# A change to a kernel

A Trainium2 kernel in raw Bass. Each change is traced through the code before it is run; then its result is given, and at the end why.

## The inputs

From the reference program:

~~~python
kernel_name = 'mk_early_fusion_d4_tok_img1024_r4_4bd99d'
~~~

The reference program's inputs, by name, type and shape:

~~~text
x: float32 [32, 3, 96, 96]
txt: float32 [32, 77, 256]
L0_tok_W: float32 [256, 768]
L0_tok_b: float32 [256]
L0_attn_Wq: float32 [256, 256]
L0_attn_bq: float32 [256]
L0_attn_Wk: float32 [256, 256]
L0_attn_bk: float32 [256]
L0_attn_Wv: float32 [256, 256]
L0_attn_bv: float32 [256]
L0_attn_Wo: float32 [256, 256]
L0_attn_bo: float32 [256]
L0_ffn_router_w: float32 [256, 16]
L0_ffn_router_b: float32 [16]
L0_ffn_w_gate: float32 [16, 256, 352]
L0_ffn_w_up: float32 [16, 256, 352]
L0_ffn_w_down: float32 [16, 352, 256]
L0_ffn_sw_gate: float32 [256, 352]
L0_ffn_sw_up: float32 [256, 352]
L0_ffn_sw_down: float32 [352, 256]
L1_attn_f_in_w: float32 [1024, 256]
L1_attn_f_conv_w: float32 [512, 4]
L1_attn_f_conv_b: float32 [512]
L1_attn_f_xproj_w: float32 [48, 512]
L1_attn_f_dt_w: float32 [512, 16]
L1_attn_f_dt_b: float32 [512]
L1_attn_f_A_log: float32 [512, 16]
L1_attn_f_D: float32 [512]
L1_attn_f_out_w: float32 [256, 512]
L1_attn_b_in_w: float32 [1024, 256]
L1_attn_b_conv_w: float32 [512, 4]
L1_attn_b_conv_b: float32 [512]
L1_attn_b_xproj_w: float32 [48, 512]
L1_attn_b_dt_w: float32 [512, 16]
L1_attn_b_dt_b: float32 [512]
L1_attn_b_A_log: float32 [512, 16]
L1_attn_b_D: float32 [512]
L1_attn_b_out_w: float32 [256, 512]
L1_ffn_fast_b: float32 [16, 16]
L1_ffn_w_fc: float32 [1024, 256]
L1_ffn_w_proj: float32 [256, 1024]
L1_ffn_u: float32 [1024, 16]
L1_ffn_v: float32 [16, 256]
L1_ffn_gate: float32 []
L2_attn_W_Q: float32 [256, 256]
L2_attn_W_K: float32 [256, 256]
L2_attn_W_V: float32 [256, 256]
L2_ffn_Wr: float32 [256, 8]
L2_ffn_br: float32 [8]
L2_ffn_W1: float32 [8, 256, 1024]
L2_ffn_b1: float32 [8, 1024]
L2_ffn_W2: float32 [8, 1024, 256]
L2_ffn_b2: float32 [8, 256]
L3_attn_time_decay: float32 [256]
L3_attn_time_first: float32 [256]
L3_attn_w_tk: float32 [256, 256]
L3_attn_w_tv: float32 [256, 256]
L3_attn_w_tr: float32 [256, 256]
L3_attn_w_ck: float32 [256, 1024]
L3_attn_w_cv: float32 [1024, 256]
L3_attn_w_cr: float32 [256, 256]
L3_attn_ln1_g: float32 [256]
L3_attn_ln1_b: float32 [256]
L3_attn_ln2_g: float32 [256]
L3_attn_ln2_b: float32 [256]
L3_attn_mix_k: float32 [1, 1, 256]
L3_attn_mix_v: float32 [1, 1, 256]
L3_attn_mix_r: float32 [1, 1, 256]
L3_attn_cmix_k: float32 [1, 1, 256]
L3_attn_cmix_r: float32 [1, 1, 256]
L3_ffn_w_q: float32 [2048, 256]
L3_ffn_keys: float32 [8, 64, 2, 128]
L3_ffn_expert_down: float32 [4096, 256]
L3_ffn_expert_up: float32 [4096, 256]
L3_ffn_norm_w: float32 [256]
~~~

## The kernel

This version passes the check below. Parts that the changes do not touch are left out, as marked.

~~~python
from contextlib import ExitStack
import numpy as np
import concourse.bass as bass
from concourse import mybir
F32 = mybir.dt.float32
BF16 = mybir.dt.bfloat16
U32 = mybir.dt.uint32
I32 = mybir.dt.int32
ALU = mybir.AluOpType
ACT = mybir.ActivationFunctionType
AX = mybir.AxisListType
P = 128
# ... lines 13 to 16 left out
N = IMG + TXT
T = B * N
D = 256
DK = D // P
GB = 4
GT = GB * N
GROUPS = B // GB
# ... lines 24 to 59 left out
class Norm:
    def __init__(self, st, mean_ps, var_ps, name="ln", width=GT):
# ... lines 62 to 71 left out
        self.log_ready = st.sem(f"{name}_log_ready")
        self.rstd_ready = st.sem(f"{name}_rstd_ready")
        self.ready = st.sem(f"{name}_ready")
    def tensor_mean(self, nc, pe, ones, x):
        for k in range(DK):
            mm = nc.tensor.matmul(self.mean_ps[:, 0:self.width], ones[:, :], x(k), start=(k == 0), stop=(k == DK - 1))
        mm.then_inc(self.mean_ready, 1)
    def tensor_var(self, nc, pe, ones):
        pe.wait_ge(self.square_ready, 1)
        for k in range(DK):
            mm = nc.tensor.matmul(self.var_ps[:, 0:self.width], ones[:, :], self.square[:, k, :],
# ... lines 83 to 88 left out
    def scalar_root(self, nc, act, eps_col):
        act.wait_ge(self.var_ready, 1)
        nc.scalar.activation(self.log_var[:, :], self.var_ps[:, 0:self.width], ACT.Ln, bias=eps_col[:, 0:1])\
            .then_inc(self.log_ready, 1)
        act.wait_ge(self.log_ready, 1)
# ... lines 94 to 97 left out
    def vector_centre(self, nc, dve, x_all):
        dve.wait_ge(self.mean_ready, 1)
        nc.vector.tensor_tensor(self.centred[:, :, :], x_all,
                                self.mean_ps[:, 0:self.width].unsqueeze(1).to_broadcast([P, DK, self.width]),
                                ALU.subtract).then_inc(self.centred_ready, 1)
    def vector_scale(self, nc, dve):
        dve.wait_ge(self.rstd_ready, 1)
        dve.wait_ge(self.centred_ready, 1)
        nc.vector.tensor_tensor(self.out[:, :, :], self.centred[:, :, :],
                                self.rstd[:, :].unsqueeze(1).to_broadcast([P, DK, self.width]),
                                ALU.mult).then_inc(self.ready, 1)
def constants(nc, c):
    with Stage(nc, "const") as st:
        zero_done, done = st.sem("zero"), st.sem("done")
        with nc.Block() as block:
            @block.gpsimd
            def _(pool):
                nc.gpsimd.memset(c["ones"][:, :], 1.0 / D).then_inc(done, 1)
                nc.gpsimd.memset(c["eps"][:, :], LN_EPS).then_inc(done, 1)
                nc.gpsimd.memset(c["ident"][:, :], 0.0).then_inc(zero_done, 1)
                pool.wait_ge(zero_done, 1)
                nc.gpsimd.affine_select(out=c["ident"][:, :], in_=c["ident"][:, :], compare_op=ALU.not_equal, fill=1.0,
                                        base=0, pattern=[[-1, P]], channel_multiplier=1).then_inc(done, 1)
                pool.wait_ge(done, 3)
        st.clear()
def tok(nc, h, c, h_text, patches, w_t, bias):
    KB = patches.shape[1]
    CB = 8
    with Stage(nc, "tok") as st:
        px = st.sbuf("px", [P, KB, B * IMG])
        w = st.sbuf("w", [P, KB, D])
        b = st.sbuf("b", [P, DK])
        ps = [st.psum(f"ps{i}") for i in range(8)]
        text_in, w_in, mm_done, tok_done = (st.sem(x) for x in ("text_in", "w_in", "mm_done", "tok_done"))
        px_in = [st.sem(f"px_in{i}") for i in range(B // CB)]
        with nc.Block() as block:
            @block.sync
            def _(sp):
                sp.dma_start(w[:, :, :], w_t).then_inc(w_in, 16)
                sp.dma_start(b[:, :], bias).then_inc(w_in, 16)
                for i in range(B // CB):
                    sp.dma_start(px[:, :, i * CB * IMG:(i + 1) * CB * IMG], patches[:, :, i * CB * IMG:(i + 1) * CB * IMG])\
                        .then_inc(px_in[i], 16)
            @block.tensor
            def _(pe):
                pe.wait_ge(w_in, 32)
                for i in range(B // CB):
                    pe.wait_ge(px_in[i], 16)
                    for m in range(DK):
                        for k in range(KB):
                            mm = nc.tensor.matmul(ps[2 * i + m][:, 0:CB * IMG], w[:, k, m * P:(m + 1) * P],
                                                  px[:, k, i * CB * IMG:(i + 1) * CB * IMG], start=(k == 0), stop=(k == KB - 1))
                        mm.then_inc(mm_done, 1)
            @block.scalar
            def _(act):
                act.dma_start(h[:, :, :], h_text).then_inc(text_in, 16)
                nc.scalar.preload_act_table_set(EXP_LN)
                act.wait_ge(text_in, 16)
                act.wait_ge(w_in, 32)
                for i in range(B // CB):
                    for m in range(DK):
                        act.wait_ge(mm_done, 2 * i + m + 1)
                        dst = h[:, m, :].rearrange("p (b n) -> p b n", n=N)[:, i * CB:(i + 1) * CB, 0:IMG]
                        nc.scalar.activation(dst, ps[2 * i + m][:, 0:CB * IMG].rearrange("p (b n) -> p b n", n=IMG),
                                             ACT.Identity, bias=b[:, m:m + 1]).then_inc(tok_done, 1)
        st.clear()
def l0_attn(nc, h, c, wq, wq_rot, wk, wk_rot, wv, wo, biases, cos, sin, even):
    H, HD = 16, 16
    UNITS = GB * 4
    with Stage(nc, "at0") as st:
        W = {x: st.sbuf(x, [P, DK, D]) for x in ("wq", "wqr", "wk", "wkr", "wv", "wo")}
        bs = st.sbuf("bs", [P, 6, DK])
        cs = st.sbuf("cos", [P, DK, N])
# ... lines 171 to 177 stand in the diff
        q = st.sbuf("q", [P, DK, GT])
# ... lines 179 to 185 stand in the diff
        mx = st.sbuf("mx", [N, UNITS, 4])
        sm = st.sbuf("sm", [N, UNITS, 4])
        rs = st.sbuf("rs", [N, UNITS, 4])
        ctxT = st.sbuf("ctxT", [P, DK, GT])
        (w_in, ones_set, proj_done, a_done, b_done, q_done, k_done, kpar_done, v_mm, v_done, s_done, mx_done, low_done,
         ex_done, sm_done, rs_done, pn_done, t_done, exT_done, av_done, ctx_done, o_done, res_done) = (
            st.sem(x) for x in ("w_in", "ones_set", "proj_done", "a_done", "b_done", "q_done", "k_done", "kpar_done", "v_mm",
                                "v_done", "s_done", "mx_done", "low_done", "ex_done", "sm_done", "rs_done", "pn_done", "t_done",
                                "exT_done", "av_done", "ctx_done", "o_done", "res_done"))
        with nc.Block() as block:
            @block.sync
            def _(sp):
                for x, src in (("wq", wq), ("wqr", wq_rot), ("wk", wk), ("wkr", wk_rot), ("wv", wv), ("wo", wo)):
                    sp.dma_start(W[x][:, :, :], src.rearrange("(k p) n -> p k n", p=P)).then_inc(w_in, 16)
                sp.dma_start(bs[:, :, :], biases).then_inc(w_in, 16)
                sp.dma_start(cs[:, :, :], cos).then_inc(w_in, 16)
                sp.dma_start(sn[:, :, :], sin).then_inc(w_in, 16)
                sp.dma_start(ev[:, :], even).then_inc(w_in, 16)
                sp.wait_ge(w_in, 160)
            @block.gpsimd
            def _(pool):
                nc.gpsimd.memset(v[:, :, :, :, :, :], 0.0).then_inc(ones_set, 1)
            @block.scalar
# ... lines 209 to 215 stand in the diff
            with nc.Block(no_gpsimd_drain=True) as block:
                @block.tensor
                def _(pe):
                    norm.tensor_mean(nc, pe, c["ones"], lambda k: h[:, k, front])
                    norm.tensor_var(nc, pe, c["ones"])
                @block.scalar
                def _(act):
                    norm.scalar(nc, act, c["eps"])
                @block.vector
# ... lines 225 to 231 stand in the diff
                def _(pe):
                    for i, x in enumerate(("wq", "wqr", "wk", "wkr")):
                        for m in range(DK):
                            for k in range(DK):
                                mm = nc.tensor.matmul(ps[2 * i + m][:, 0:GT], W[x][:, k, m * P:(m + 1) * P],
                                                      norm.out[:, k, :], start=(k == 0), stop=(k == DK - 1))
                            mm.then_inc(proj_done, 1)
                    for b in range(GB):
                        if b % 2 == 0:
                            pe.wait_ge(b_done if b else a_done, 2)
                        bank = ps[2 * (b // 2)]
                        for k in range(DK):
                            mm = nc.tensor.matmul(bank[0:N, (b % 2) * D:(b % 2 + 1) * D], norm.out[:, k, b * N:(b + 1) * N],
# ... lines 245 to 294 stand in the diff
                            if m == 0:
                                pe.wait_ge(ctx_done, k + 1)
                            mm = nc.tensor.matmul(ps[m][:, 0:GT], W["wo"][:, k, m * P:(m + 1) * P], ctxT[:, k, :],
                                                  start=(k == 0), stop=(k == DK - 1))
                        mm.then_inc(o_done, 1)
                @block.scalar
                def _(act):
                    for b in range(0, GB, 2):
                        act.wait_ge(v_mm, b // 2 + 1)
                        for odd in range(2):
# ... lines 305 to 322 stand in the diff
                            nc.scalar.activation(norm.square[:, :, :], norm.centred[:, :, :], ACT.Square)\
                                .then_inc(norm.square_ready, 1)
# ... lines 325 to 331 stand in the diff
                def _(pool):
                    for u in range(UNITS):
                        pool.wait_ge(rs_done, u + 1)
                        e = ex[:, u % NE, :].rearrange("p (j n) -> p j n", n=N)
                        nc.gpsimd.tensor_tensor(e, e, rs[:, u, :].unsqueeze(2).to_broadcast([N, 4, N]), ALU.mult).then_inc(pn_done, 1)
                @block.vector
                def _(dve):
                    def table(t, m):
                        return t[:, m, :].unsqueeze(1).to_broadcast([P, GB, N])
                    def rows(ap):
                        return ap.rearrange("p (b n) -> p b n", n=N)
                    for i in range(2):
                        for m in range(DK):
                            j = 2 * i + m
                            dve.wait_ge(proj_done, 4 * i + m + 1)
                            nc.vector.scalar_tensor_tensor(out=rows(rot_a[:, j, :]), in0=rows(ps[4 * i + m][:, 0:GT]),
                                                           scalar=bs[:, 2 * i, m:m + 1], in1=table(cs, m),
                                                           op0=ALU.add, op1=ALU.mult).then_inc(a_done, 1)
                        for m in range(DK):
                            j = 2 * i + m
                            dve.wait_ge(proj_done, 4 * i + 2 + m + 1)
                            nc.vector.scalar_tensor_tensor(out=rows(rot_b[:, j, :]), in0=rows(ps[4 * i + 2 + m][:, 0:GT]),
                                                           scalar=bs[:, 2 * i + 1, m:m + 1], in1=table(sn, m),
                                                           op0=ALU.add, op1=ALU.mult).then_inc(b_done, 1)
                        for m in range(DK):
                            j = 2 * i + m
                            dve.wait_ge(b_done, j + 1)
                            dve.wait_ge(a_done, j + 1)
                            dst, done = ((q, q_done), (kk, k_done))[i]
                            nc.vector.tensor_tensor(dst[:, m, :], rot_a[:, j, :], rot_b[:, j, :], ALU.add).then_inc(done, 1)
                    dve.wait_ge(k_done, 2)
                    for par in range(2):
                        for m in range(DK):
# ... lines 365 to 371 stand in the diff
                        if u >= NE:
                            dve.wait_ge(ex_done, u - NE + 1)
                        nc.vector.tensor_tensor(low[:, u % NE, :].rearrange("p (j n) -> p j n", n=N), s,
                                                mx[:, u, :].unsqueeze(2).to_broadcast([N, 4, N]), ALU.subtract)\
                            .then_inc(low_done, 1)
                    def total(u):
                        dve.wait_ge(ex_done, u + 1)
                        nc.vector.tensor_reduce(sm[:, u, :], ex[:, u % NE, :].rearrange("p (j n) -> p j n", n=N), AX.X, ALU.add)\
                            .then_inc(sm_done, 1)
                        dve.wait_ge(sm_done, u + 1)
                        nc.vector.reciprocal(rs[:, u, :], sm[:, u, :]).then_inc(rs_done, 1)
                    for u in range(UNITS + 1):
                        if u < UNITS:
                            shift(u)
                        if u >= 1:
                            total(u - 1)
                        if front is not None and u == CENTRE:
                            norm.vector_centre(nc, dve, h[:, :, front])
                        if front is not None and u == SCALE:
                            norm.vector_scale(nc, dve)
                    for m in range(DK):
                        dve.wait_ge(o_done, m + 1)
                        nc.vector.scalar_tensor_tensor(out=h[:, m, back], in0=ps[m][:, 0:GT],
                                                       scalar=bs[:, 5, m:m + 1], in1=h[:, m, back],
                                                       op0=ALU.add, op1=ALU.add).then_inc(res_done, 1)
            st.clear()
        prepare(group_cols(0))
        with nc.Fori(0, GROUPS - 1) as g:
            step(group_cols(g + 1), group_cols(g))
        step(None, group_cols(GROUPS - 1))
def l2_attn(nc, h, c, wq, wk, wv):
    MASKED = -1e30
    with Stage(nc, "at2") as st:
        W = {x: st.sbuf(x, [P, DK, D]) for x in ("wq", "wk", "wv")}
        mask = st.sbuf("mask", [N, N])
        ps = [st.psum(f"ps{i}") for i in range(8)]
        S_BANK, N_BANK, Q_BANK, V_BANK = 0, 1, (2, 3, 4, 5), (6, 7)
        norm = Norm(st, ps[N_BANK], ps[N_BANK])
        q = st.sbuf("q", [P, DK, GT])
        kk = st.sbuf("k", [P, DK, GT])
        v = st.sbuf("v", [N, GB, D])
        sc = st.sbuf("sc", [N, GB, N])
        low = st.sbuf("low", [N, GB, N])
        ex = st.sbuf("ex", [N, GB, N])
        pr = st.sbuf("pr", [N, GB, N])
        prT = st.sbuf("prT", [N, GB, N])
        mx, sm, rs = (st.sbuf(x, [N, GB]) for x in ("mx", "sm", "rs"))
        (w_in, zero, masked, proj_done, qk_done, v_mm, v_done, s_done, sc_done, mx_done, low_done, ex_done, sm_done, rs_done,
         pr_done, t_done, prT_done, o_done, res_done) = (
            st.sem(x) for x in ("w_in", "zero", "masked", "proj_done", "qk_done", "v_mm", "v_done", "s_done", "sc_done",
                                "mx_done", "low_done", "ex_done", "sm_done", "rs_done", "pr_done", "t_done", "prT_done",
                                "o_done", "res_done"))
        with nc.Block() as block:
            @block.sync
            def _(sp):
                for x, src in (("wq", wq), ("wk", wk), ("wv", wv)):
                    sp.dma_start(W[x][:, :, :], src.rearrange("(k p) n -> p k n", p=P)).then_inc(w_in, 16)
                sp.wait_ge(w_in, 48)
            @block.gpsimd
            def _(pool):
                nc.gpsimd.memset(mask[:, :], 0.0).then_inc(zero, 1)
                pool.wait_ge(zero, 1)
                nc.gpsimd.affine_select(out=mask[:, :], in_=mask[:, :], compare_op=ALU.is_ge, fill=MASKED,
                                        base=0, pattern=[[-1, N]], channel_multiplier=1).then_inc(masked, 1)
            @block.scalar
            def _(act):
                nc.scalar.preload_act_table_set(EXP_LN)
        st.clear()
        def step(front, back):
            with nc.Block(no_gpsimd_drain=True) as block:
                @block.tensor
                def _(pe):
                    if front is not None:
                        norm.tensor_mean(nc, pe, c["ones"], lambda k: h[:, k, front])
                    if back is not None:
                        for b in range(GB):
                            for k in range(DK):
                                mm = nc.tensor.matmul(ps[S_BANK][0:N, b * N:(b + 1) * N], q[:, k, b * N:(b + 1) * N],
                                                      kk[:, k, b * N:(b + 1) * N], start=(k == 0), stop=(k == DK - 1))
                        mm.then_inc(s_done, 1)
                    if front is not None:
                        norm.tensor_var(nc, pe, c["ones"])
# ... lines 454 to 460 left out
                    if back is not None:
                        pe.wait_ge(pr_done, 1)
                        for b in range(GB):
                            mm = nc.tensor.transpose(ps[S_BANK][0:N, b * N:(b + 1) * N], pr[:, b, :], c["ident"][0:N, 0:N])
                        mm.then_inc(t_done, 1)
# ... lines 466 to 483 left out
                def _(act):
# ... lines 485 to 488 left out
                    if back is not None:
                        act.wait_ge(low_done, 1)
                        nc.scalar.activation(ex[:, :, :], low[:, :, :], ACT.Exp).then_inc(ex_done, 1)
                    if front is not None:
                        if back is not None:
                            act.wait_ge(s_done, 1)
                        for i in range(4):
                            act.wait_ge(proj_done, i + 1)
                            dst = (q, kk)[i // 2]
                            nc.scalar.activation(dst[:, i % 2, :], ps[Q_BANK[i]][:, 0:GT], ACT.Copy).then_inc(qk_done, 1)
                    if back is not None:
                        act.wait_ge(t_done, 1)
                        nc.scalar.activation(prT[:, :, :], ps[S_BANK][0:N, 0:GT].rearrange("p (b n) -> p b n", n=N), ACT.Copy)\
                            .then_inc(prT_done, 1)
                    if front is not None:
                        if back is not None:
                            act.wait_ge(o_done, DK)
                        for b in range(0, GB, 2):
                            act.wait_ge(v_mm, b // 2 + 1)
                            nc.scalar.activation(v[:, b:b + 2, :], ps[V_BANK[b // 2]][0:N, :].rearrange("p (b d) -> p b d", b=2),
                                                 ACT.Copy).then_inc(v_done, 1)
                @block.vector
                def _(dve):
                    if front is not None:
                        norm.vector_centre(nc, dve, h[:, :, front])
                    if back is not None:
                        dve.wait_ge(s_done, 1)
                        nc.vector.scalar_tensor_tensor(out=sc[:, :, :], in0=ps[S_BANK][0:N, 0:GT].rearrange("p (b n) -> p b n", n=N),
# ... lines 517 to 521 left out
                        nc.vector.tensor_tensor(low[:, :, :], sc[:, :, :], mx[:, :].unsqueeze(2).to_broadcast([N, GB, N]),
                                                ALU.subtract).then_inc(low_done, 1)
# ... lines 524 to 541 left out
def moe(nc, h, c, router_w, router_b, gate_up, down, slots_in, slots_out):
# ... lines 543 to 545 left out
    FB = [(f, min(P, F - f)) for f in range(0, F, P)]
# ... lines 547 to 552 left out
    with Stage(nc, "moe") as st:
        ps = [st.psum(f"ps{i}") for i in range(8)]
# ... lines 555 to 561 left out
        with Stage(nc, "rt") as sr:
# ... lines 563 to 570 left out
            with Stage(nc, "rn") as sn:
# ... lines 572 to 595 left out
                def route(front, back, row):
                    with nc.Block(no_gpsimd_drain=True) as block:
                        @block.tensor
                        def _(pe):
                            if front is not None:
                                norm.tensor_mean(nc, pe, c["ones"], lambda k: h[:, k, front])
# ... lines 602 to 613 left out
                            if front is not None:
                                norm.tensor_var(nc, pe, c["ones"])
                        @block.scalar
                        def _(act):
                            if back is not None:
                                nc.scalar.activation(normed[:, :, back], norm.out[:, :, :], ACT.Copy).then_inc(kept, 1)
                            if front is not None:
                                norm.scalar(nc, act, c["eps"])
                            if back is not None:
                                for i in range(GB // 2):
                                    act.wait_ge(turned, i + 1)
                                    nc.scalar.activation(token_rows[0:N, bass.ds(row + 2 * i, 2), :],
                                                         ps[3 + i][0:N, :].rearrange("p (b d) -> p b d", b=2), ACT.Copy)\
# ... lines 627 to 646 left out
            with Stage(nc, "ch") as sc:
# ... lines 648 to 662 left out
                UNITS = [(g, f) for g in range(GROUPS) for f in range(len(FB))]
                with nc.Block() as block:
# ... lines 665 to 687 left out
                    def _(act):
                        act.wait_ge(step, 2)
                        nc.scalar.activation(ex[:, :, :], shifted[:, :, :], ACT.Exp).then_inc(counted, 1)
                        for u, (g, f) in enumerate(UNITS):
# ... lines 692 to 697 left out
                    def _(pe):
# ... lines 699 to 704 left out
                        for u, (g, f) in enumerate(UNITS):
# ... lines 706 to 715 left out
                    def _(dve):
# ... lines 717 to 768 left out
                        for u, (g, f) in enumerate(UNITS):
# ... lines 770 to 782 left out
        with Stage(nc, "xp") as sx:
# ... lines 784 to 796 left out
            O_BANK = (7, 5, 7)
# ... lines 798 to 809 left out
            with nc.Fori(0, E // EI) as g:
                with nc.Block(no_gpsimd_drain=True) as block:
# ... lines 812 to 828 left out
                    def _(pe):
                        def turn(i):
                            if i:
                                pe.wait_ge(landed[i % 2], 64 * ((i + 1) // 2))
                                pe.wait_ge(xT_done, 3 * i)
                            for t in range(NT):
                                for k in range(DK):
                                    r = TILES[t][1]
                                    dst = ps[k][:, t * P:(t + 1) * P] if t < FULL else ps[2][:, k * LAST:(k + 1) * LAST]
                                    mm = nc.tensor.transpose(dst, rows_in[i % 2][0:r, t, k * P:(k + 1) * P], c["ident"][0:r, 0:r])
                            mm.then_inc(turned, 1)
                        turn(0)
                        for i in range(EI):
# ... lines 842 to 859 left out
                            if i + 1 < EI:
                                turn(i + 1)
# ... lines 862 to 872 left out
                    def _(act):
                        for i in range(EI):
                            act.wait_ge(turned, i + 1)
                            for k in range(DK):
                                nc.scalar.activation(xT[i % 2][:, k, 0:FULL * P], ps[k][:, :], ACT.Copy).then_inc(xT_done, 1)
                            nc.scalar.activation(xT[i % 2][:, :, FULL * P:C], ps[2][:, 0:DK * LAST].rearrange("p (k r) -> p k r", k=DK),
                                                 ACT.Copy).then_inc(xT_done, 1)
# ... lines 880 to 905 left out
        with Stage(nc, "sh") as ss:
# ... lines 907 to 916 left out
            with nc.Fori(0, GROUPS) as g:
                with nc.Block(no_gpsimd_drain=True) as block:
# ... lines 919 to 930 left out
                    def _(pe):
                        for m in range(DK):
                            for f, (f0, fn) in enumerate(FB):
                                nc.tensor.matmul(ps[6 + m][:, 0:GT], shared_dn[0:fn, f, m * P:(m + 1) * P],
                                                 shared_hid[0:fn, f, group_cols(g)], start=(f == 0), stop=False, skip_group_check=True)
                        for b in range(GB):
                            pe.wait_ge(mixed_done, b + 1)
                            for m in range(DK):
                                mm = nc.tensor.matmul(ps[6 + m][:, b * N:(b + 1) * N], mixed[:, b, m * P:(m + 1) * P],
                                                      c["ident"][0:N, 0:N], start=False, stop=(b == GB - 1), skip_group_check=True)
# ... lines 941 to 964 left out
def mamba(nc, h, c, params):
    INNER = params[0]["in_t"].shape[1] // 2
    IB = INNER // P
    S = params[0]["a_log"].shape[2]
# ... lines 969 to 977 left out
    with Stage(nc, "ssm_late") as sl, Stage(nc, "ssm") as st:
# ... lines 979 to 989 left out
        ps = [st.psum(f"ps{i}") for i in range(8)]
        Y_BANK, B_BANK, C_BANK, X_BANK, Z_BANK = ps[0:2], ps[2:4], ps[4:6], ps[6], ps[7]
        norm = Norm(st, X_BANK, X_BANK)
# ... lines 993 to 1065 left out
        MEAN, CENTRE, SQUARE, VAR, RSTD, SCALE = -1, 1, 4, 4, 9, 10
# ... lines 1067 to 1080 left out
        def half(d, rec, front, norm_in, out_cols):
            f = 1 - d
            with nc.Block(no_gpsimd_drain=True) as block:
# ... lines 1084 to 1088 left out
                def _(pe):
# ... lines 1090 to 1094 left out
                    def spread_c(q):
                        if q >= 2:
                            pe.wait_ge(s["hc_done"], JS * (q - 1))
                        nc.tensor.matmul(C_BANK[q % 2][:, 0:GT], pick[:, S + q % S, :], parts[d][:, :], start=True, stop=True)\
                            .then_inc(s["c_mm"], 1)
                    def beside(i):
                        if norm_in is not None and i == MEAN:
                            norm.tensor_mean(nc, pe, c["ones"], lambda k: h[:, k, norm_in])
                        if norm_in is not None and i == VAR:
                            norm.tensor_var(nc, pe, c["ones"])
# ... lines 1105 to 1114 left out
                        if i in X_MM:
# ... lines 1116 to 1118 left out
                            elif norm_in is not None:
# ... lines 1120 to 1124 left out
                        if i in Z_MM:
# ... lines 1126 to 1128 left out
                            elif out_cols is not None:
# ... lines 1130 to 1141 left out
                        if i in DT_MM:
# ... lines 1143 to 1146 left out
                            elif m == 1:
# ... lines 1148 to 1175 left out
                def _(act):
                    def input_row(q):
# ... lines 1178 to 1181 left out
                        nc.scalar.activation(bc[:, q % CB, :], B_BANK[q % 2][:, 0:GT], ACT.Copy).then_inc(s["bc_done"], 1)
                    def beside(i):
                        if norm_in is not None and i == SQUARE:
# ... lines 1185 to 1187 left out
                        if norm_in is not None and i == RSTD:
                            act.wait_ge(norm.var_ready, 1)
                            nc.scalar.activation(norm.log_var[:, :], norm.var_ps[:, 0:GT], ACT.Ln, bias=c["eps"][:, 0:1])\
                                .then_inc(norm.log_ready, 1)
                            act.wait_ge(norm.log_ready, 1)
# ... lines 1193 to 1201 left out
                        if i in Z_RAW:
                            m = Z_RAW.index(i)
                            act.wait_ge(s["z_mm"], m + 1)
                            nc.scalar.activation(z[f][:, m, :], Z_BANK[:, 0:GT], ACT.Copy).then_inc(s["z_raw"], 1)
# ... lines 1206 to 1215 left out
                        if i == HI:
                            act.wait_ge(s["xp_done"], 1)
                            nc.scalar.activation(dt_in[0:R, :], X_BANK[DT0:DT0 + R, 0:GT], ACT.Copy).then_inc(s["dt_in_done"], 1)
                            nc.scalar.activation(parts[f][:, :], X_BANK[0:DT0, 0:GT], ACT.Copy).then_inc(s["hi_done"], 1)
                        if i == MID:
                            act.wait_ge(s["rest_done"], 1)
                            nc.scalar.activation(parts[f][0:2 * BC, :], rest[0:2 * BC, :], ACT.Copy).then_inc(s["mid_done"], 1)
# ... lines 1223 to 1269 left out
                def _(dve):
# ... lines 1271 to 1287 left out
                    def output_term(i):
# ... lines 1289 to 1293 left out
                        nc.vector.tensor_tensor(hc[:, i % NB, :], hs[:, i % NB, :], C_BANK[q % 2][:, 0:GT], ALU.mult)\
# ... lines 1295 to 1302 left out
                    def beside(i):
                        if norm_in is not None and i == CENTRE:
# ... lines 1305 to 1308 left out
                        if norm_in is not None and i == SCALE:
# ... lines 1310 to 1376 left out
def l1_ffn(nc, h, c, w_fc, w_proj, u_t, v, fast_b, gate):
    HID, RANK = w_fc.shape[0], v.shape[0]
    HB = HID // P
    with Stage(nc, "l1f") as st:
        ps = [st.psum(f"ps{i}") for i in range(8)]
        wfcT = st.sbuf("wfcT", [P, DK, HID])
        wprojT = st.sbuf("wprojT", [P, HB, D])
        with Stage(nc, "l1w") as sw:
# ... lines 1385 to 1396 left out
            with nc.Block() as block:
# ... lines 1398 to 1438 left out
                def _(act):
                    nc.scalar.preload_act_table_set(EXP_LN)
                    act.wait_ge(loaded, 96)
                    for j in range(2):
                        act.wait_ge(low_mm, j + 1)
                        nc.scalar.activation(low[:, j * 512:(j + 1) * 512], ps[j][0:RANK, :], ACT.Copy, scale=gt[:, 0:1])\
                            .then_inc(low_ready, 1)
                    for i in range(HB + DK * HB // 4):
                        act.wait_ge(turned, i + 1)
                        bank = ps[2 + i % 6]
                        if i < HB:
                            dst = wfcT[:, i // 4, (i % 4) * 256:(i % 4) * 256 + 256]
                            nc.scalar.activation(dst, bank[:, 0:256], ACT.Copy).then_inc(copied, 1)
                        else:
                            m = i - HB
                            nc.scalar.activation(wprojT[:, 2 * m:2 * m + 2, :].rearrange("p a d -> p (a d)"),
                                                 bank[:, :], ACT.Copy).then_inc(copied, 1)
# ... lines 1456 to 1483 left out
        norm = Norm(st, ps[0], ps[1])
# ... lines 1485 to 1488 left out
        def step(front, back):
            with nc.Block(no_gpsimd_drain=True) as block:
                @block.tensor
                def _(pe):
# ... lines 1493 to 1501 left out
                    if front is not None:
                        norm.tensor_mean(nc, pe, c["ones"], lambda k: h[:, k, front])
                    for m in range(4):
                        up(m)
                    if front is not None:
                        norm.tensor_var(nc, pe, c["ones"])
# ... lines 1508 to 1553 left out
def l2_ffn(nc, h, c, wr, br, w1, b1, w2, b2, row_expert):
# ... lines 1555 to 1557 left out
    with Stage(nc, "ex2") as st:
        ps = [st.psum(f"ps{i}") for i in range(8)]
        normed = st.sbuf("normed", [P, DK, T])
        means = st.sbuf("means", [P, DK, B])
        with Stage(nc, "rt2") as sr:
# ... lines 1563 to 1565 left out
            with nc.Fori(0, GROUPS // NW) as g:
                with nc.Block(no_gpsimd_drain=True) as block:
                    @block.tensor
                    def _(pe):
                        for i, norm in enumerate(norms):
                            norm.tensor_mean(nc, pe, c["ones"], lambda k: h[:, k, group_cols(g * NW + i)])
                        for norm in norms:
                            norm.tensor_var(nc, pe, c["ones"])
                    @block.scalar
                    def _(act):
# ... lines 1576 to 1582 left out
                        for i, norm in enumerate(norms):
                            act.wait_ge(norm.ready, 1)
                            nc.scalar.activation(normed[:, :, group_cols(g * NW + i)], norm.out[:, :, :], ACT.Copy).then_inc(kept, 1)
# ... lines 1586 to 1657 left out
        with nc.Fori(0, GROUPS) as g:
            with nc.Block(no_gpsimd_drain=True) as block:
# ... lines 1660 to 1692 left out
                def _(act):
                    nc.scalar.activation(x_in[:, :, :], normed[:, :, group_cols(g)], ACT.Copy).then_inc(x_done, 1)
# ... lines 1695 to 1715 left out
def rwkv(nc, h, c, wk, wv, wr, ck, cv, cr, cols):
# ... lines 1717 to 1721 left out
    with Stage(nc, "rw_late") as sl, Stage(nc, "rw") as st:
# ... lines 1723 to 1729 left out
        ps = [st.psum(f"ps{i}") for i in range(8)]
        norms = [Norm(st, ps[0], ps[0], f"ln{i}") for i in range(3)]
        T_BANK = ((1, 2), (3, 1), (2, 3))
        C_BANK, O_BANK = (4, 5), (6, 7)
# ... lines 1734 to 1752 left out
        names = ("loaded", "set", "rested", "h1_done", "back_done", "mix_done", "k_mm", "v_mm", "r_mm", "k_done", "v_done",
                 "M_done", "d1_done", "d2_done", "a_done", "s_done", "ln_done", "pp_done", "dl_done", "min_done", "e_done",
# ... lines 1755 to 1791 left out
        def step(front, back_cols):
            with nc.Block(no_gpsimd_drain=True) as block:
# ... lines 1794 to 1798 left out
                def _(pe):
                    def hidden(m):
# ... lines 1801 to 1804 left out
                        for k in range(DK):
                            mm = nc.tensor.matmul(ps[C_BANK[m % 2]][:, 0:GT], w_ck[:, k, m * P:(m + 1) * P], mixed[:, 3, k, :],
# ... lines 1807 to 1826 left out
                    def project(i, x, done):
                        pe.wait_ge(s["mix_done"], DK * (i + 1))
                        for m in range(DK):
# ... lines 1830 to 1833 left out
                            for k in range(DK):
                                mm = nc.tensor.matmul(ps[T_BANK[i][m]][:, 0:GT], W[x][:, k, m * P:(m + 1) * P],
                                                      mixed[:, i, k, :], start=(k == 0), stop=(k == DK - 1))
                            mm.then_inc(done, 1)
                    if front is not None:
                        norms[0].tensor_mean(nc, pe, c["ones"], lambda k: h[:, k, front])
                    channel_gate()
                    if front is not None:
                        norms[0].tensor_var(nc, pe, c["ones"])
                    hidden(0)
                    hidden(1)
                    if front is not None:
                        pe.wait_ge(norms[0].ready, 1)
                        norms[1].tensor_mean(nc, pe, c["ones"], lambda k: norms[0].out[:, k, :])
                    hidden(2)
                    hidden(3)
                    if front is not None:
                        norms[1].tensor_var(nc, pe, c["ones"])
# ... lines 1852 to 1861 left out
                    if front is not None:
                        pe.wait_ge(s["x2_done"], 1)
                        norms[2].tensor_mean(nc, pe, c["ones"], lambda k: x2[:, k, :])
                        norms[2].tensor_var(nc, pe, c["ones"])
                @block.scalar
                def _(act):
                    def rectify(m):
# ... lines 1869 to 1873 left out
                        nc.scalar.activation(relu[:, m % 2, :], ps[C_BANK[m % 2]][:, 0:GT], ACT.Relu).then_inc(s["relu_done"], 1)
                    def raw_gate():
                        if back_cols is not None:
                            for k in range(DK):
                                act.wait_ge(s["cr_mm"], k + 1)
                                nc.scalar.activation(cg[:, k, :], ps[O_BANK[k]][:, 0:GT], ACT.Copy).then_inc(s["cg_raw"], 1)
# ... lines 1880 to 1900 left out
                    def shifted(i, mix, ready):
                        act.wait_ge(s["h1_done"] if i < 3 else s["h2_done"], ready)
                        for k in range(DK):
                            nc.scalar.activation(rows(back[:, i, k, :])[:, :, 1:N], rows(h1[:, k, :])[:, :, 0:N - 1],
                                                 ACT.Copy, scale=rest[:, mix, k:k + 1]).then_inc(s["back_done"], 1)
# ... lines 1906 to 1912 left out
                    for k in range(DK):
                        act.wait_ge(s["k_mm"], k + 1)
                        nc.scalar.activation(kp[:, k, :, 1:N + 1], rows(ps[T_BANK[0][k]][:, 0:GT]), ACT.Copy).then_inc(s["k_done"], 1)
                    for k in range(DK):
                        act.wait_ge(s["v_mm"], k + 1)
                        nc.scalar.activation(v[:, k, :], ps[T_BANK[1][k]][:, 0:GT], ACT.Copy).then_inc(s["v_done"], 1)
                    for k in range(DK):
                        act.wait_ge(s["d1_done"], k + 1)
                        nc.scalar.activation(d1[:, k, :], d1[:, k, :], ACT.Exp).then_inc(s["a_done"], 1)
                        act.wait_ge(s["d2_done"], k + 1)
                        nc.scalar.activation(d2[:, k, :], d2[:, k, :], ACT.Exp).then_inc(s["a_done"], 1)
                    for k in range(DK):
                        act.wait_ge(s["s_done"], k + 1)
# ... lines 1926 to 1931 left out
                    for k in range(DK):
                        act.wait_ge(s["r_mm"], k + 1)
                        nc.scalar.activation(rg[:, k, :], ps[T_BANK[2][k]][:, 0:GT], ACT.Sigmoid).then_inc(s["rg_done"], 1)
# ... lines 1935 to 1943 left out
                def _(dve):
# ... lines 1945 to 2010 left out
                    for k in range(DK):
                        dve.wait_ge(s["a_done"], 2 * k + 2)
                        nc.vector.tensor_tensor_scan(s_[:, k, :], d1[:, k, :], d2[:, k, :], 0.0, ALU.mult, ALU.add)\
                            .then_inc(s["s_done"], 1)
# ... lines 2015 to 2065 left out
def peer(nc, h, c, wq, keys_t, down_t, up, norm_w, out):
    HEADS, KEYS, TOP = keys_t.shape[1] // 2, keys_t.shape[2], 8
    CH = HEADS * TOP
    EB = KEYS // 2
    PB = 2
# ... lines 2071 to 2075 left out
    with Stage(nc, "peer_out") as so, Stage(nc, "peer") as st:
        out_sent = so.sem("out_sent")
        big_in = so.sem("big_in")
        ps = [st.psum(f"ps{i}") for i in range(8)]
# ... lines 2080 to 2120 left out
        norm = Norm(st, ps[0], ps[0], "ln", PT)
# ... lines 2122 to 2136 left out
        i2u, odd = (st.sbuf(x, [N, PB * CH], U32) for x in ("i2u", "odd"))
# ... lines 2138 to 2143 left out
        names = ("sq2", "ms_mm", "log2_done", "rms_done", "xn_done", "sim_mm", "top_done", "idx_done", "pair_done", "best_done", "at_done",
                 "split_done", "hit_done", "mul_done", "sel_done", "u_done", "bits_done", "code_done", "t_done", "ct_done",
# ... lines 2146 to 2150 left out
        def best_experts(dve):
# ... lines 2152 to 2195 left out
            nc.vector.tensor_scalar(odd[:, :], i2u[:, :], 1, None, ALU.bitwise_and).then_inc(s["bits_done"], 1)
            nc.vector.tensor_scalar(half_[:, :], i2u[:, :], 1, None, ALU.logical_shift_right).then_inc(s["bits_done"], 1)
            dve.wait_ge(s["bits_done"], 2)
            nc.vector.scalar_tensor_tensor(out=codes[:, 0, :], in0=odd[:, :], scalar=float(KEYS),
# ... lines 2200 to 2206 left out
        def step(front, back):
            with nc.Block(no_gpsimd_drain=True) as block:
# ... lines 2209 to 2216 left out
                def _(pe):
# ... lines 2218 to 2234 left out
                    if front is not None:
                        norm.tensor_mean(nc, pe, c["ones"], lambda k: h[:, k, front])
                    if back is not None:
                        hidden(0)
                    if front is not None:
                        norm.tensor_var(nc, pe, c["ones"])
# ... lines 2241 to 2243 left out
                    if front is not None:
                        pe.wait_ge(s["sq2"], 1)
                        for k in range(DK):
                            mm = nc.tensor.matmul(ps[0][:, 0:PT], c["ones"][:, :], norm.square[:, k, :],
# ... lines 2248 to 2274 left out
                    if front is not None:
# ... lines 2276 to 2278 left out
                        mm.then_inc(s["t_done"], 1)
                @block.scalar
                def _(act):
# ... lines 2282 to 2290 left out
                    if back is not None:
                        for i in range(max(HU, NC)):
# ... lines 2293 to 2296 left out
                            if i < NC:
                                t0, n = CHUNKS[i]
                                act.wait_ge(s["g_mm"], i + 1)
                                nc.scalar.activation(weight[:, :, :, t0:t0 + n],
                                                     ps[4 + i % HB][:, 0:n * PB * EB].rearrange("p (t b j) -> p j b t", b=PB, j=EB),
                                                     ACT.Copy).then_inc(s["evac_done"], 1)
                    if front is not None:
                        act.wait_ge(s["t_done"], 1)
# ... lines 2305 to 2307 left out
                        nc.scalar.activation(codesT[:, :, :].rearrange("p a n -> p (a n)"), ps[7][:, 0:3 * N], ACT.Copy)\
# ... lines 2309 to 2370 left out
def early_fusion(nc, a, out):
    with Stage(nc, "net") as st:
        h = st.sbuf("h", [P, DK, T])
        c = dict(ones=st.sbuf("ones", [P, P]), ident=st.sbuf("ident", [P, P]), eps=st.sbuf("eps", [P, 1]))
# ... lines 2375 to 2391 left out
def rope_tables():
# ... lines 2393 to 2395 left out
    cos, sin = np.ones((D, N), np.float32), np.zeros((D, N), np.float32)
# ... lines 2397 to 2406 left out
def layout(I):
# ... lines 2408 to 2415 left out
    turn = np.arange(D) ^ 1
    cos, sin, even = rope_tables()
    biases = np.stack([feature_cols(v) for v in (w("bq"), w("bq")[turn], w("bk"), w("bk")[turn], w("bv"), w("bo"))], 1)
    out["l0_attn"] = dict(wq=w("Wq"), wq_rot=w("Wq")[:, turn], wk=w("Wk"), wk_rot=w("Wk")[:, turn], wv=w("Wv"), wo=w("Wo"),
# ... lines 2420 to 2471 left out
~~~

## The check

Each version is built for the chip and then run in the instruction-level simulator with its race detector on. The run must end, and the outputs must be finite and agree with the reference within bounds. A version can fail by a data race, a semaphore race, a deadlock, NaN or inf, wrong values, a read of memory that it has not written, or a refusal by the build. The simulator fills memory that was never written with NaN and refuses most reads of bytes that still belong to an earlier tile. The race detector takes semaphore waits and drains, with what follows from them, as order. Queue order serves between TensorE's matmuls and transposes, except in the row-tile case below; on another engine it does not order a compute instruction's write after an earlier compute instruction's read, whatever the distance. It also counts as data races, when nothing orders them, two engines on one PSUM bank and 32-partition quadrant, reads included; two matmuls from different row tiles of one tiling mode into one bank and quadrant; and two Pool instructions in which different Q7 cores both read or both write the same 16 partitions, the cores being counted from each operand's start partition. A wait on an engine's compute instruction covers its earlier compute instructions. Most reads of SBUF or PSUM bytes last written under another tensor's name are refused, padding included.

## Change 1, to the kernel above

~~~diff
--- before.py
+++ after.py
@@ -171,7 +171,7 @@
         sn = st.sbuf("sin", [P, DK, N])
         ev = st.sbuf("even", [P, 2])
         ps = [st.psum(f"ps{i}") for i in range(8)]
-        N_BANK = 7
+        N_BANK = 5
         norm = Norm(st, ps[N_BANK], ps[N_BANK])
         rot_a = st.sbuf("rot_a", [P, 4, GT])
         rot_b = st.sbuf("rot_b", [P, 4, GT])
@@ -179,7 +179,7 @@
         kk = st.sbuf("k", [P, DK, GT])
         kpar = [st.sbuf("k_even", [P, DK, GT]), st.sbuf("k_odd", [P, DK, GT])]
         v = st.sbuf("v", [N, GB, H // 2, 2, 2, HD])
-        NE = 4
+        NE = 8
         low = st.sbuf("shifted", [N, NE, 4 * N])
         ex = st.sbuf("ex", [N, NE, 4 * N])
         exT = st.sbuf("exT", [N, NE, 4 * N])
@@ -209,7 +209,7 @@
             def _(act):
                 nc.scalar.preload_act_table_set(EXP_LN)
         st.clear()
-        S_BANK, T_BANK, C_BANK = (0, 1, 2), (3, 4), (5, 6)
+        S_BANK, T_BANK, C_BANK = (0, 1, 2, 3), (4, 5), (6, 7)
         def head(r, j):
             return 8 * (j // 2) + 2 * r + j % 2
         def prepare(front):
@@ -225,7 +225,9 @@
                 def _(dve):
                     norm.vector(nc, dve, h[:, :, front])
             st.clear()
-        MEAN, CENTRE, SQUARE, VAR, RSTD, SCALE = 1, 3, 5, 6, 9, 10
+        CENTRE, SQUARE, VAR_PAIR, RSTD, SCALE = 1, 1, 1, 3, 10
+        PAIRS = UNITS // 2
+        LAG = 3
         def step(front, back):
             with nc.Block(no_gpsimd_drain=True) as block:
                 @block.tensor
@@ -245,50 +247,57 @@
                                                   W["wv"][:, k, :], start=(k == 0), stop=(k == DK - 1))
                         if b % 2:
                             mm.then_inc(v_mm, 1)
-                    def scores(u):
-                        b, r = u // 4, u % 4
-                        if u < 3:
+                    def scores(p):
+                        b, r0 = p // 2, 2 * (p % 2)
+                        if p < 2:
                             pe.wait_ge(v_done, GB)
                             pe.wait_ge(b_done, 4)
                             pe.wait_ge(q_done, 2)
                             pe.wait_ge(kpar_done, 4)
                         else:
-                            pe.wait_ge(low_done, u - 2)
+                            pe.wait_ge(low_done, 2 * (p - 1))
                         for j in range(4):
                             m = j // 2
-                            mm = nc.tensor.matmul(ps[S_BANK[u % 3]][0:N, j * N:(j + 1) * N],
-                                                  q[32 * r:32 * r + 32, m, b * N:(b + 1) * N],
-                                                  kpar[j % 2][32 * r:32 * r + 32, m, b * N:(b + 1) * N], start=True, stop=True)
-                        mm.then_inc(s_done, 1)
+                            for r in (r0, r0 + 1):
+                                mm = nc.tensor.matmul(ps[S_BANK[r]][0:N, j * N:(j + 1) * N],
+                                                      q[32 * r:32 * r + 32, m, b * N:(b + 1) * N],
+                                                      kpar[j % 2][32 * r:32 * r + 32, m, b * N:(b + 1) * N], start=True, stop=True)
+                        mm.then_inc(s_done, 2)
                     def turn(u):
                         pe.wait_ge(pn_done, u + 1)
                         if u >= 2:
                             pe.wait_ge(exT_done, u - 1)
+                        elif u == 1 and front is not None:
+                            pe.wait_ge(norm.log_ready, 1)
                         for j in range(4):
                             mm = nc.tensor.transpose(ps[T_BANK[u % 2]][0:N, j * N:(j + 1) * N],
                                                      ex[:, u % NE, j * N:(j + 1) * N], c["ident"][0:N, 0:N])
                         mm.then_inc(t_done, 1)
-                    def values(u):
-                        b, r = u // 4, u % 4
-                        pe.wait_ge(exT_done, u + 1)
+                    def values(b):
+                        pe.wait_ge(exT_done, 4 * b + 4)
                         for j in range(4):
                             m, odd = j // 2, j % 2
-                            mm = nc.tensor.matmul(ps[C_BANK[m]][32 * r:32 * r + 32, b * N:(b + 1) * N],
-                                                  v[:, b, 4 * m + r, odd, :, :].rearrange("p a e -> p (a e)"),
-                                                  exT[:, u % NE, j * N:(j + 1) * N], start=(odd == 0), stop=(odd == 1),
-                                                  skip_group_check=True)
+                            for r in range(4):
+                                u = 4 * b + r
+                                mm = nc.tensor.matmul(ps[C_BANK[m]][32 * r:32 * r + 32, b * N:(b + 1) * N],
+                                                      v[:, b, 4 * m + r, odd, :, :].rearrange("p a e -> p (a e)"),
+                                                      exT[:, u % NE, j * N:(j + 1) * N], start=(odd == 0), stop=(odd == 1),
+                                                      skip_group_check=True)
                         mm.then_inc(av_done, 1)
-                    for u in range(UNITS + 3):
-                        if u < UNITS:
-                            scores(u)
-                        if 2 <= u <= UNITS + 1:
-                            turn(u - 2)
-                        if u >= 3:
-                            values(u - 3)
-                        if front is not None and u == MEAN:
-                            norm.tensor_mean(nc, pe, c["ones"], lambda k: h[:, k, front])
-                        if front is not None and u == VAR:
+                    if front is not None:
+                        pe.wait_ge(a_done, 4)
+                        norm.tensor_mean(nc, pe, c["ones"], lambda k: h[:, k, front])
+                    for p in range(PAIRS + 3):
+                        if p < PAIRS:
+                            scores(p)
+                        if front is not None and p == VAR_PAIR:
                             norm.tensor_var(nc, pe, c["ones"])
+                        if p >= 4 and p % 2 == 0:
+                            values(p // 2 - 2)
+                        if 2 <= p <= PAIRS + 1:
+                            turn(2 * p - 4)
+                            turn(2 * p - 3)
+                    values(GB - 1)
                     pe.wait_ge(low_done, UNITS)
                     for m in range(DK):
                         for k in range(DK):
@@ -305,18 +314,19 @@
                             nc.scalar.activation(v[:, b:b + 2, :, odd, odd, :],
                                                  ps[b][0:N, :].rearrange("p (b h o e) -> p b h o e", b=2, o=2, e=HD)[:, :, :, odd, :],
                                                  ACT.Copy).then_inc(v_done, 1)
-                    for u in range(UNITS + 2):
+                    for u in range(UNITS + LAG):
                         if u < UNITS:
                             act.wait_ge(low_done, u + 1)
                             if u >= NE:
                                 act.wait_ge(t_done, u - NE + 1)
                             nc.scalar.activation(ex[:, u % NE, :], low[:, u % NE, :], ACT.Exp, scale=HD ** -0.5)\
                                 .then_inc(ex_done, 1)
-                        if u >= 2:
-                            act.wait_ge(t_done, u - 1)
-                            if u - 2 >= NE:
-                                act.wait_ge(av_done, u - NE - 1)
-                            nc.scalar.activation(exT[:, (u - 2) % NE, :], ps[T_BANK[(u - 2) % 2]][0:N, 0:4 * N], ACT.Copy)\
+                        if u >= LAG:
+                            w = u - LAG
+                            act.wait_ge(t_done, w + 1)
+                            if w >= NE:
+                                act.wait_ge(av_done, (w - NE) // 4 + 1)
+                            nc.scalar.activation(exT[:, w % NE, :], ps[T_BANK[w % 2]][0:N, 0:4 * N], ACT.Copy)\
                                 .then_inc(exT_done, 1)
                         if front is not None and u == SQUARE:
                             act.wait_ge(norm.centred_ready, 1)
@@ -325,7 +335,7 @@
                         if front is not None and u == RSTD:
                             norm.scalar_root(nc, act, c["eps"])
                     for m in range(DK):
-                        act.wait_ge(av_done, UNITS)
+                        act.wait_ge(av_done, GB)
                         nc.scalar.activation(ctxT[:, m, :], ps[C_BANK[m]][:, 0:GT], ACT.Identity, bias=bs[:, 4, m:m + 1])\
                             .then_inc(ctx_done, 1)
                 @block.gpsimd
@@ -365,7 +375,7 @@
                             nc.vector.tensor_scalar(kpar[par][:, m, :], kk[:, m, :], ev[:, par:par + 1], None, ALU.mult)\
                                 .then_inc(kpar_done, 1)
                     def shift(u):
-                        s = ps[S_BANK[u % 3]][0:N, 0:4 * N].rearrange("p (j n) -> p j n", n=N)
+                        s = ps[S_BANK[u % 4]][0:N, 0:4 * N].rearrange("p (j n) -> p j n", n=N)
                         dve.wait_ge(s_done, u + 1)
                         nc.vector.tensor_reduce(mx[:, u, :], s, AX.X, ALU.max).then_inc(mx_done, 1)
                         dve.wait_ge(mx_done, u + 1)
~~~

### Trace

1. The diff, hunk by hunk:
   - `N_BANK` goes from 7 to 5, which moves the norm's mean and variance.
   - `NE` goes from 4 to 8 and sizes `low`, `ex` and `exT`.
   - `S_BANK` becomes (0,1,2,3), `T_BANK` (4,5) and `C_BANK` (6,7).
   - The norm's schedule constants change; `PAIRS` and `LAG = 3` are new.
   - PE: `scores` works on pairs with `s_done` +2, `turn(1)` waits on `log_ready`, `values` works per batch `b`, the mean moves ahead of the loop, and there is a new loop plus a closing `values(GB - 1)`.
   - ACT: the lag becomes 3, and `exT` slots are guarded by batch counts of `av_done`.
   - ACT: the context evacuation waits `av_done` for `GB`.
   - DVE: `shift` reads `S_BANK[u % 4]`.

2. Bank 5. Does the early mean overwrite a live projection? Projections put `wk`, m=1 in ps[5], and DVE reads it as `ps[4 * i + m]` with i=1, m=1, the fourth `a_done`. `pe.wait_ge(a_done, 4)` stands before `tensor_mean`. The variance into the same bank waits `square_ready`, which follows `centred_ready`, DVE's read of the mean. `turn(1)` is the next writer of bank 5 and waits `log_ready`, which follows ACT's read of the variance. `turn(3)` waits `exT_done` 2. Bank 5 is ordered throughout.

3. SBUF growth from `NE`: three tiles gain 4 slots of 4N fp32 each, 192N bytes per partition. With GT = 4N within one bank of 512 fp32, N is at most 128, so growth is at most 24 KiB. The constants and the remaining residents are not all printed, so no total can be formed.

4. Scores. For p=0, r is 0 and 1, into banks 0 and 1; for p=1, r is 2 and 3, into banks 2 and 3. Do two row tiles share a bank? Row tile r always uses `S_BANK[r]`, so each bank sees a single row tile. p=2 reuses banks 0 and 1 and waits `low_done` 2, the shifts of units 0 and 1; p=7 reuses banks 2 and 3 and waits `low_done` 12, through unit 11. First use waits `v_done` 4 and `b_done` 4, which cover the earlier V and projection reads. The +2 sits on the pair's last matmul; the Trainium skill's TensorE page says matmuls complete in program order, so both units are finished. `u % 4` equals r, so `shift` reads the right bank.

5. Is there a cycle around the norm?
   - PE p=0 and p=1 issue units 0 to 3, then `tensor_var` waits `square_ready`.
   - DVE at u=1 runs `shift(1)`, `total(0)` and the centre; `total(0)` needs `ex_done` 1, from ACT u=0.
   - ACT u=1 then squares, which releases the variance.
   - ACT u=3 first copies w=0 on `t_done` 1, which `turn(0)` gives at p=2 ahead of `turn(1)`. It then takes the root, whose `log_ready` releases `turn(1)`.

   No cycle here.

6. Middle trips.
   - p=4: `values(0)` waits `exT_done` 4, made by ACT u=6. That trip needs `low_done` 7, so scores(3), and `t_done` 4, so `turn(3)`. Both are issued at p=3.
   - p=6: `values(1)` waits `exT_done` 8, at ACT u=10, needing `low_done` 11 from scores(5) and `t_done` 8 from p=5.
   - p=8: `values(2)` waits 12, at ACT u=14, needing scores(7) and `turn(11)`, both from p=7.

   Slot reuse holds: w=8 waits `av_done` 1, w=12 waits 2; exp(8) waits `t_done` 1, and `shift(8)` waits `ex_done` 1. All progress.

7. Accumulation in `values`. Does interleaving r break the start flags? For each bank m and quadrant r the order is odd=0 with start, then odd=1 without. Other r values write other quadrants, and the skill's PSUM page has `first_mm` clear bits only in the written quadrants. Columns of completed batches keep their data. The sums are right.

8. Last trips. `UNITS` = 16 and `PAIRS` = 8, so `range(PAIRS + 3)` gives p = 0 to 10. The test `p >= 4 and p % 2 == 0` is true for p = 4, 6, 8 and 10, calling `values(0)`, `values(1)`, `values(2)` and `values(3)`. After the loop stands `values(GB - 1)`, which is `values(3)` again. Batch 3 is therefore computed twice. p=9 has already issued turns 14 and 15, so the p=10 call can complete on `exT_done` 16.

9. What does the second call meet? `av_done` is 4 after the p=10 call. ACT's `act.wait_ge(av_done, GB)` passes at 4, and its activation reads `ps[C_BANK[m]][:, 0:GT]`, banks 6 and 7, all quadrants and every batch's columns. PE's second `values(3)` waits only `exT_done` 16, already reached, and writes columns 3N to 4N of those banks, starting with `start=True` into bank 6. Could a line hold PE until ACT has read? PE's next waits, `low_done` 16 and `ctx_done` k+1, come after the second call. Could ACT wait for the second call? That would need `av_done` 5, and the wait is for 4. Nothing orders ACT's read with PE's writes, so the same bytes, bank and quadrants are accessed by two engines.

10. Does the repeat do other damage? It would write the same final sums, and the output matmul still waits `ctx_done`. An extra count of 5 satisfies every `>=` wait, so it causes no hang. `prepare` runs before any step and does not touch `C_BANK`. The collision occurs in every `step`, with or without `front`.

11. Forecast: the duplicated `values(3)` leaves PE writing banks 6 and 7 unordered with ACT's context evacuation. It is present on every schedule and would be met in the first step. The earlier bank, slot and semaphore changes closed; an SBUF refusal cannot be excluded but nothing printed points to it. A data race is expected.

Verdict before the run: it fails with a data race (chance of passing: 4 in 100).

### Result

The version failed with a data race.

~~~text
PsumBankConflict: PSUM bank conflict (core 0): Activation READ(at0_ps6) and the earlier PE WRITE(at0_ps6) both use PSUM bank 6, partitions 0-31, and nothing orders them: the earlier instruction is PE instruction #277 and engine Activation is only synchronized with PE instructions through #272.
Prior Instruction I-634 :  PE Matmult out=[dt.float32@at0_ps6_set+339:[[512, 32], [1, 113]]] in=[dt.float32@at0_exT_set+1921:[[3616, 113], [1, 113]], dt.float32@at0_v_set+1568:[[2048, 113], [1, 32]]] start_tensor_calc=False stop_tensor_calc=True tile_size=(128, 32) tile_position=(0, 0) 
Current Instruction I-748 : ACT Activation wait:S[at0_av_done]>=4 out=[dt.float32@at0_ctxT_set:[[904, 128], [1, 452]]] in=[dt.float32@at0_ps6_set:[[512, 128], [1, 452]], dt.float32@at0_bs_set+8:[[12, 128], [1, 1]], 1, 0] func=ActivationFunctionType.Identity  update:S[at0_ctx_done]++1
~~~

## Trying a fix

Steps 8 and 9 found this fault. PE #272 ends the `values(3)` of p=10, which brings `at0_av_done` to 4; #277 belongs to the closing `values(GB - 1)`: offset 339 is 3*113, batch 3, r=0, odd=1. Its write of `at0_ps6` is unordered with `I-748`. Batch 3 must be issued once; the closing line is surplus.

~~~diff
--- before.py
+++ after.py
@@ -298,5 +298,4 @@
                             turn(2 * p - 4)
                             turn(2 * p - 3)
-                    values(GB - 1)
                     pe.wait_ge(low_done, UNITS)
                     for m in range(DK):
~~~

Without the closing call, the p=10 call is the last write of banks 6 and 7, and its increment makes `av_done` 4, the count ACT waits for. Each of the four batches is still computed once, after turns 14 and 15 at p=9. No count, bank or space grows. The remaining risk is a second fault in the output projection or a later step, but the waits on `low_done`, `ctx_done` and `exT_done` still close, so a pass is likely. Chance of passing: 94 in 100.

The patched version passed the check.

The run confirms that the closing call was the surplus one; the patched version was not run on a chip. The patch cures the fault: each batch is computed once and ACT's wait for `GB` covers the last call. It adds no wait and gives up nothing, since the repeat produced the same sums. Of the four batches only batch 3 comes after turns 14 and 15; batches 0, 1 and 2 are computed at p=4, 6 and 8, before those turns. Ending the loop at `range(PAIRS + 2)` and keeping the closing call would serve equally.

## Why change 1 failed

The deciding rule is in the check, and the Trainium skill's PSUM page has it too: two engines on one bank and quadrant need an order. Before the change `values(u - 3)` issued each unit once, and ACT's wait for `UNITS` covered the last call.

A chip would be harmed where the accesses overlap (not run): that page gives `PSUM_COLLISION` and wrong reads, and the repeat's `start=True` briefly replaces full sums with half sums.

The trace in hindsight. Step 8 decided it, by listing the trips that call `values`, and step 9 by setting ACT's threshold against the one wait of the second call; both hold. Step 10 rightly adds that the repeat leaves the final sums alone, so the order of the accesses was the whole fault.

Step 3 rested on left-out lines for the space total; the build produced a program, so that doubt is settled. At N = 113 the growth is 21,696 bytes per partition. The pass of the patched version bears out the claim that the other bank, slot and semaphore changes close.

To carry over. When a software-pipelined loop is regrouped and a tail call is added after it, list every index the loop's guard already issues, including its drain trips. A repeated call races when the consumer's threshold is met by the first one and nothing orders the second one's writes with the consumer's read, in PSUM or in SBUF.
